# A change to a kernel

A Trainium2 kernel in raw Bass. Each change is traced through the code before it is run; then its result is given, and at the end why.

## The inputs

From the reference program:

~~~python
kernel_name = 'mk_recurrent_d1_jaxref_r4_831326'
_drawn_inputs = setup_inputs
def setup_inputs(seed: int=0):
    np.random.seed(seed)
    _w = jnp.asarray
    def _L0_attn_setup():
        import jax, jax.numpy as jnp
        import numpy as np
        from math import sqrt
        EMBED_DIM = 256
        NUM_HEADS = 16
        HEAD_DIM = EMBED_DIM // NUM_HEADS
        CAUSAL = True
        key = jax.random.key(seed)
        ks = jax.random.split(key, 5)
        B, S, E = (2, 512, EMBED_DIM)
        x = jax.random.normal(ks[0], (B, S, E), dtype=jnp.float32)
        scale = 1.0 / sqrt(E)
        Wq = jax.random.normal(ks[1], (E, E), dtype=jnp.float32) * scale
        Wk = jax.random.normal(ks[2], (E, E), dtype=jnp.float32) * scale
        Wv = jax.random.normal(ks[3], (E, E), dtype=jnp.float32) * scale
        Wo = jax.random.normal(ks[4], (E, E), dtype=jnp.float32) * scale
        return {'x': x, 'Wq': Wq, 'Wk': Wk, 'Wv': Wv, 'Wo': Wo}
    _L0_attn_in = _L0_attn_setup()
    def _L0_ffn_setup():
        import jax, jax.numpy as jnp
        import numpy as np
        DIM = 256
        HIDDEN = 768
        SCALE = 1.0 / 127.0
        def _dequant(w_int, dtype):
            return w_int.astype(dtype) * jnp.asarray(SCALE, dtype)
        key = jax.random.key(seed)
        k_x, k_g, k_u, k_d = jax.random.split(key, 4)
        x = jax.random.normal(k_x, (4, 512, DIM), dtype=jnp.float32)
        w_gate = jax.random.randint(k_g, (HIDDEN, DIM), -127, 128, dtype=jnp.int32)
        w_up = jax.random.randint(k_u, (HIDDEN, DIM), -127, 128, dtype=jnp.int32)
        w_down = jax.random.randint(k_d, (DIM, HIDDEN), -127, 128, dtype=jnp.int32)
        return {'x': x, 'w_gate': w_gate, 'w_up': w_up, 'w_down': w_down}
    _L0_ffn_in = _L0_ffn_setup()
    _d = {'L0_attn_x': _L0_attn_in['x'], 'L0_attn_Wq': _L0_attn_in['Wq'], 'L0_attn_Wk': _L0_attn_in['Wk'], 'L0_attn_Wv': _L0_attn_in['Wv'], 'L0_attn_Wo': _L0_attn_in['Wo'], 'L0_ffn_w_gate': _L0_ffn_in['w_gate'], 'L0_ffn_w_up': _L0_ffn_in['w_up'], 'L0_ffn_w_down': _L0_ffn_in['w_down']}
    _x0 = _d['L0_attn_x']
    _d['L0_attn_x'] = jax.random.normal(jax.random.fold_in(jax.random.key(seed), 1), (16, 512, 256), dtype=_x0.dtype)
    del _x0
    return _d
def setup_inputs(seed=0):
    import zlib
    import numpy as np
    out = dict(_drawn_inputs(seed))
    spreads = {}
    factors = {}
    for name, (base, spread) in spreads.items():
        noise = np.random.default_rng([zlib.crc32(name.encode()), seed]).standard_normal(out[name].shape)
        drawn = base * np.exp(spread * noise) if base else spread * noise
        out[name] = jnp.asarray(drawn.astype(out[name].dtype))
    for name, factor in factors.items():
        out[name] = (out[name] * factor).astype(out[name].dtype)
    return out
~~~

## The kernel

This version passes the check below.

~~~python
import concourse.bass as bass
from concourse import mybir
from contextlib import ExitStack
FP32, F32R, BF16, INT32 = mybir.dt.float32, mybir.dt.float32r, mybir.dt.bfloat16, mybir.dt.int32
ACT = mybir.ActivationFunctionType
ALU = mybir.AluOpType
AX = mybir.AxisListType
P = 128
B, S, E = 16, 512, 256
H = 16
D = E // H
F = 768
KT = E // P
FT = F // P
TT = S // P
PAIRS = H // 2
HALF = 2 * P
ROWS = 3 * D
MROW = ROWS
VW = D + 1
SCALE_W = 1.0 / 127.0
SCALE_S = 1.0 / D ** 0.5
EPS = 1e-5
MASKED = -3.0e38
SEG = [(0,), (1,), (2, 3)]
COUNT = dict(
    f_tr=KT, f_qk=4, f_v=2, f_gu=2 * FT, f_dn=TT, f_op=TT, f_mt=1, f_sm=44, f_st=48, f_pv=12,
    d_ln=3, d_rs=1, d_rc=2, d_xn=1, d_xh=KT, d_xl=KT, d_qh=4, d_ql=4, d_v=2, d_t=2 * FT, d_a=2 * FT, d_h=2 * FT,
    d_hh=2 * FT, d_hl=2 * FT, d_t2=TT, d_g=TT, d_y=TT, d_fin=TT, d_nmh=1, d_nml=1, d_sm=44, d_ex=48,
    d_mk=12, d_ov=4, d_on=2, d_oh=2, d_ol=2)
def maxima_banks():
    banks = []
    for first in (0, PAIRS // 2):
        for parity in (0, 1):
            for i, together in ((0, 4), (1, 2), (2, 1), (3, 1)):
                for j in range(first, first + PAIRS // 2, together):
                    banks.append((i, parity, range(j, j + together)))
    return banks
MAXIMA = maxima_banks()
def merge(a, b):
    out, ta, tb = [], sum(c for c, _ in a), sum(c for c, _ in b)
    i = j = 0
    ca = cb = 0.0
    while i < len(a) or j < len(b):
        if j >= len(b) or (i < len(a) and ca / ta <= cb / tb):
            ca += a[i][0]
            out.append(a[i])
            i += 1
        else:
            cb += b[j][0]
            out.append(b[j])
            j += 1
    return out
def attention_units():
    units = []
    for n in range(13):
        if n < 12:
            for c in range(4):
                units.append(((.22, .16, .22)[n % 3], ("st", 0, 4 * n + c)))
        if n:
            units.append(((1.0, .8, 1.0)[(n - 1) % 3], ("pv", 0, n - 1)))
        if n in (6, 7, 8, 10):
            units.append((0., ({6: "od", 7: "or", 8: "ob", 10: "on"}[n], 0, 0)))
    return units
def feed_forward_units(half, ahead):
    units = []
    for f in range(FT + 1):
        if f < FT:
            units.append((1.3, ("gu", ahead, half * FT + f)))
        if f:
            units.append((0., ("hs", ahead, half * FT + f - 1)))
    return units + [(2.0, ("dn", ahead, 2 * half + j)) for j in range(2)]
def next_batch_units():
    early = [(.5, ("tr", 1, 0)), (.5, ("tr", 1, 1)), (1.3, ("qk", 1, 0)), (1.3, ("qk", 1, 1)), (1.3, ("v", 1, 0)),
             (0., ("ls", 1, 0)), (1.3, ("qk", 1, 2)), (1.3, ("qk", 1, 3)), (1.3, ("v", 1, 1)), (0., ("ls", 1, 1)),
             (0., ("xc", 1, 0))]
    ffn = feed_forward_units(0, 1)
    maxima = [(.4, ("sm", 1, k)) for k in range(len(MAXIMA))]
    return early + ffn[:3] + merge(ffn[3:], maxima)
def schedule(last=True, current=True, following=True):
    second = feed_forward_units(1, 0)
    head = [(0., ("ld", 1, 0))] + second[:6]
    fill = [(0., ("ln", 1, 0)), (0., ("od", -1, 1))] + second[6:9] + [(0., ("or", -1, 1))] + second[9:12]
    fill += [(0., ("ob", -1, 1))] + second[12:] + [(0., ("on", -1, 1))] + next_batch_units()[:2]
    fill += [(.7, ("op", -1, j)) for j in range(TT)] + next_batch_units()[2:]
    units, n = [], 0
    for _, u in head + merge(attention_units(), fill) + [(0., ("mt", 1, 0))]:
        bank = None
        if u[0] in RELEASED:
            bank = n % 3
            n += 1
        if {-1: last, 0: current, 1: following}[u[1]]:
            units.append((*u, bank))
    return units
RELEASED = dict(tr="d_xl", qk="d_ql", v="d_v", gu="d_h", dn="d_g", op="d_y", mt="d_nml")
def build(nc, x, wqT, wkT, wvT, woT, wgT, wuT, wdT, out, scratch_qk, scratch_o, scratch_r):
    with ExitStack() as ctx:
        def sb(name, shape, dt=FP32):
            return ctx.enter_context(nc.sbuf_tensor(name, shape, dt))
        def bank(name):
            return ctx.enter_context(nc.psum_tensor(name, [P, 512], FP32))
        def sem(name):
            return ctx.enter_context(nc.semaphore(name))
        W = {w: [sb(f"w{w}_{part}", [P, k, n]) for part in ("hi", "lo")]
             for w, k, n in (("k", KT, E), ("q", KT, E), ("v", KT, E), ("g", KT, F), ("u", KT, F), ("d", FT, E), ("o", KT, E))}
        X = [sb(f"x{i}", [P, TT, E]) for i in range(2)]
        XIN = sb("x_in", [P, TT, E])
        XN = sb("xn", [P, TT, E])
        STATS = sb("stats", [P, TT, 6])
        MV = sb("mv", [P, TT, 2])
        VAR = sb("var", [P, TT])
        RSTD = sb("rstd", [P, TT])
        MINUS_HALF = sb("minus_half", [P, TT])
        XT = [sb(f"xt_{part}", [P, KT, S]) for part in ("hi", "lo")]
        QKP = [sb(f"qk_{part}", [P, 2, S]) for part in ("hi", "lo")]
        QS = [sb(f"q_stack{i}", [P, PAIRS, S]) for i in range(2)]
        KS = [sb(f"k_stack{i}", [P, PAIRS, S]) for i in range(2)]
        V = [sb(f"v{i}", [P, TT, H, VW]) for i in range(2)]
        MX = sb("row_max", [P, 64])
        NM = [sb(f"neg_max_{part}", [64, P]) for part in ("hi", "lo")]
        PR = sb("probs", [P, 2, 4, 512])
        O = sb("o", [P, 2, S])
        OC = sb("o_compact", [P, S])
        SUMS = sb("sums", [64, 64])
        RSUMS = sb("sum_reciprocals", [64, 64])
        RDEN = sb("o_reciprocals", [P, S])
        OT = [sb(f"o_{part}", [P, KT, S]) for part in ("hi", "lo")]
        T = sb("tanh", [P, 2, HALF])
        HF = sb("h", [P, 2, HALF])
        HT = [sb(f"h_{part}", [P, FT, HALF]) for part in ("hi", "lo")]
        T2 = sb("tanh_out", [P, E])
        GATES = sb("gates", [P, 2, TT, E])
        G = [GATES[:, i, :, :] for i in range(2)]
        Y = sb("y", [P, 2, E])
        IDF = sb("identity", [P, P])
        IDB = sb("identity_bf16", [P, P], BF16)
        MASK = sb("causal_mask", [P, 4, P], BF16)
        ZERO = sb("zeros", [P, 512], BF16)
        MISC = [bank(f"misc{i}") for i in range(3)]
        SMB = [bank(f"maxima{i}") for i in range(2)]
        STB = [bank(f"scores{i}") for i in range(2)]
        PVB = bank("values")
        sems = {name: sem(name) for name in COUNT}
        s_const, s_fixed, s_passed = sem("s_const"), sem("s_fixed"), sem("s_passed")
        s_w = {w: sem(f"s_w{w}") for w in W}
        c_wf, c_wh, c_wl = sem("c_wf"), sem("c_wh"), sem("c_wl")
        s_xc, s_sum, s_rst = sem("s_xc"), sem("s_sum"), sem("s_rst")
        s_x, s_out, s_m = sem("s_x"), sem("s_out"), sem("s_m")
        s_qkst = [sem(f"s_qkst{i}") for i in range(2)]
        s_stack = {w: sem(f"s_stack_{w}") for w in "kq"}
        s_ost = [sem(f"s_ost{i}") for i in range(2)]
        s_oc = [sem(f"s_oc{i}") for i in range(2)]
        def r(ap):
            return ap.bitcast(F32R)
        def nth(name, beta, k):
            return beta * COUNT[name] + k + 1
        def wait(e, s, value, apart=False):
            if isinstance(value, int) and value <= 0:
                return
            e.wait_ge(s, value)
            if (apart or e is nc.sync) and not isinstance(value, int):
                e.sem_inc(s_passed, 1)
        def after(e, name, beta, k, apart=False):
            wait(e, sems[name], nth(name, beta, k), apart)
        def signal(ins, name):
            ins.then_inc(sems[name], 1)
        def parts_product(dst, lhs, rhs, start, stop):
            todo = [(0, 0), (0, 1), (1, 0)]
            for j, (a, b) in enumerate(todo):
                last = nc.tensor.matmul(dst, r(lhs[a]), r(rhs[b]), start=start and j == 0, stop=stop and j == 2)
            return last
        def u_ld(en, e, beta, par, k, bank, prev):
            if en == "sp":
                after(e, "d_xn", beta - 1, 0)
                wait(e, s_xc, 16 * beta)
                e.dma_start(XIN[:], x[beta].rearrange("(t p) e -> p t e", p=P)).then_inc(s_x, 16)
        def u_xc(en, e, beta, par, k, bank, prev):
            if en == "sp":
                wait(e, s_out, 32 * (beta - 1))
                wait(e, s_x, 16 * (beta + 1))
                e.dma_start(X[par][:], XIN[:]).then_inc(s_xc, 16)
        def u_ln(en, e, beta, par, k, bank, prev):
            if en == "dve":
                wait(e, s_x, 16 * (beta + 1))
                for t in range(TT):
                    last = e.bn_stats(STATS[:, t, :], XIN[:, t, :])
                signal(last, "d_ln")
                after(e, "d_ln", beta, 0, apart=True)
                for t in range(TT):
                    last = e.bn_aggr(MV[:, t, :], STATS[:, t, :])
                signal(last, "d_ln")
                after(e, "d_ln", beta, 1)
                signal(e.tensor_scalar_add(VAR[:], MV[:, :, 1], EPS), "d_ln")
                after(e, "d_rs", beta, 0)
                after(e, "f_tr", beta - 1, KT - 1)
                for t in range(TT):
                    last = e.tensor_scalar(XN[:, t, :], XIN[:, t, :], MV[:, t, 0:1], RSTD[:, t:t + 1],
                                           ALU.subtract, ALU.mult)
                signal(last, "d_xn")
            elif en == "pool":
                after(e, "d_ln", beta, 2)
                signal(e.tensor_tensor(RSTD[:], VAR[:], MINUS_HALF[:], ALU.pow), "d_rs")
        def u_tr(en, e, beta, par, k, bank, prev):
            if en == "pe":
                after(e, "d_xn", beta, 0)
                prev(e)
                for t in range(TT):
                    last = e.transpose(bank[:, t * P:(t + 1) * P], XN[:, t, k * P:(k + 1) * P], IDF[:])
                signal(last, "f_tr")
            elif en == "act":
                after(e, "f_tr", beta, k)
                signal(e.activation(r(XT[0][:, k, :]), bank[:], ACT.Copy), "d_xh")
            elif en == "dve":
                after(e, "d_xh", beta, k)
                signal(e.tensor_tensor(r(XT[1][:, k, :]), bank[:], XT[0][:, k, :], ALU.subtract), "d_xl")
        def u_qk(en, e, beta, par, k, bank, prev):
            w, m = "kkqq"[k], k % 2
            if en == "pe":
                after(e, "d_xl", beta, KT - 1)
                prev(e)
                for t in range(KT):
                    last = parts_product(bank[:], [part[:, t, m * P:(m + 1) * P] for part in W[w]],
                                         [part[:, t, :] for part in XT], t == 0, t == KT - 1)
                signal(last, "f_qk")
            elif en == "act":
                after(e, "f_qk", beta, k)
                wait(e, s_qkst[m], 64 * beta + 32 * (k // 2))
                signal(e.activation(r(QKP[0][:, m, :]), bank[:], ACT.Copy), "d_qh")
            elif en == "dve":
                after(e, "d_qh", beta, k)
                signal(e.tensor_tensor(r(QKP[1][:, m, :]), bank[:], QKP[0][:, m, :], ALU.subtract), "d_ql")
            elif en == "sp":
                wait(e, s_stack[w], 96 * beta)
                after(e, "d_ql", beta, k)
                for part in range(2):
                    e.dma_start(scratch_qk[k // 2, part, m * P:(m + 1) * P, :], QKP[part][:, m, :])\
                     .then_inc(s_qkst[m], 16)
        def u_ls(en, e, beta, par, k, bank, prev):
            if en == "sp":
                for m in range(2):
                    wait(e, s_qkst[m], 64 * beta + 32 * (k + 1))
                stack, order = ((KS[par], (0, 0, 1)), (QS[par], (0, 1, 0)))[k]
                for slot, part in enumerate(order):
                    rows = scratch_qk[k, part].rearrange("(pair parity d) s -> parity d pair s", parity=2, d=D)
                    for parity in range(2):
                        at = 64 * parity + D * slot
                        e.dma_start(stack[at:at + D, :, :], rows[parity]).then_inc(s_stack["kq"[k]], 16)
        def u_v(en, e, beta, par, k, bank, prev):
            if en == "pe":
                prev(e)
                for j in range(2):
                    t = 2 * k + j
                    for kt in range(KT):
                        last = parts_product(bank[:, j * E:(j + 1) * E], [part[:, kt, t * P:(t + 1) * P] for part in XT],
                                             [part[:, kt, :] for part in W["v"]], kt == 0, kt == KT - 1)
                signal(last, "f_v")
            elif en == "act":
                after(e, "f_v", beta, k)
                for j in range(2):
                    last = e.activation(V[par][:, 2 * k + j, :, 0:D],
                                        bank[:, j * E:(j + 1) * E].rearrange("p (h d) -> p h d", d=D), ACT.Copy)
                signal(last, "d_v")
        def u_gu(en, e, beta, par, k, bank, prev):
            half, f = divmod(k, FT)
            slot = k % 2
            if en == "pe":
                prev(e)
                for j, w in enumerate("gu"):
                    for kt in range(KT):
                        last = parts_product(bank[:, j * HALF:(j + 1) * HALF],
                                             [part[:, kt, f * P:(f + 1) * P] for part in W[w]],
                                             [part[:, kt, half * HALF:(half + 1) * HALF] for part in XT],
                                             kt == 0, kt == KT - 1)
                signal(last, "f_gu")
            elif en == "act":
                after(e, "f_gu", beta, k)
                after(e, "d_h", beta, k - 2)
                signal(e.activation(T[:, slot, :], bank[:, 0:HALF], ACT.Tanh, scale=0.5 * SCALE_W), "d_t")
            elif en == "dve":
                after(e, "d_t", beta, k)
                signal(e.scalar_tensor_tensor(out=T[:, slot, :], in0=T[:, slot, :], scalar=1.0, in1=bank[:, 0:HALF],
                                              op0=ALU.add, op1=ALU.mult), "d_a")
                after(e, "d_a", beta, k)
                after(e, "d_hl", beta, k - 2)
                signal(e.scalar_tensor_tensor(out=HF[:, slot, :], in0=bank[:, HALF:2 * HALF],
                                              scalar=0.5 * SCALE_W * SCALE_W, in1=T[:, slot, :],
                                              op0=ALU.mult, op1=ALU.mult), "d_h")
        def u_hs(en, e, beta, par, k, bank, prev):
            f, slot = k % FT, k % 2
            if en == "act":
                after(e, "d_h", beta, k)
                signal(e.activation(r(HT[0][:, f, :]), HF[:, slot, :], ACT.Copy), "d_hh")
            elif en == "pool":
                after(e, "d_hh", beta, k)
                signal(e.tensor_tensor(r(HT[1][:, f, :]), HF[:, slot, :], HT[0][:, f, :], ALU.subtract), "d_hl")
        def u_dn(en, e, beta, par, k, bank, prev):
            half, j = divmod(k, 2)
            if en == "pe":
                after(e, "d_hl", beta, half * FT + FT - 1)
                prev(e)
                for f in range(FT):
                    last = parts_product(bank[:, 0:E], [part[:, f, j * P:(j + 1) * P] for part in HT],
                                         [part[:, f, :] for part in W["d"]], f == 0, f == FT - 1)
                signal(last, "f_dn")
            elif en == "act":
                after(e, "f_dn", beta, k)
                after(e, "d_g", beta, k - 1)
                signal(e.activation(T2[:], bank[:, 0:E], ACT.Tanh, scale=0.5 * SCALE_W), "d_t2")
            elif en == "dve":
                after(e, "d_t2", beta, k)
                signal(e.scalar_tensor_tensor(out=G[par][:, k, :], in0=T2[:], scalar=1.0, in1=bank[:, 0:E],
                                              op0=ALU.add, op1=ALU.mult), "d_g")
        def u_sm(en, e, beta, par, k, bank, prev):
            i, parity, pairs = MAXIMA[k]
            keys, n = P * (i + 1), len(pairs)
            low = 64 * parity
            scores = SMB[k % 2][:, 0:n * keys].rearrange("p (n t) -> p n t", n=n)
            if en == "pe":
                if k == 0:
                    for w in "kq":
                        wait(e, s_stack[w], 96 * (beta + 1))
                after(e, "d_sm", beta, k - 2)
                for j, pair in enumerate(pairs):
                    nc.tensor.matmul(scores[:, j, :], r(QS[par][low:low + ROWS, pair, i * P:(i + 1) * P]),
                                     r(KS[par][low:low + ROWS, pair, 0:keys]), start=j == 0, stop=False,
                                     skip_group_check=True)
                last = nc.tensor.matmul(scores[:, :, i * P:keys], IDB[:], MASK[:, 0:n, :], start=False, stop=True,
                                        skip_group_check=True)
                signal(last, "f_sm")
            elif en == "dve":
                after(e, "f_sm", beta, k)
                at = parity * 32 + pairs[0] * 4 + i
                signal(e.tensor_reduce(MX[:, at:at + 4 * (n - 1) + 1:4], scores, axis=AX.X, op=ALU.max), "d_sm")
        def u_mt(en, e, beta, par, k, bank, prev):
            if en == "pe":
                prev(e)
                after(e, "d_sm", beta, len(MAXIMA) - 1, apart=True)
                signal(e.transpose(bank[0:64, 0:P], MX[:], IDF[:]), "f_mt")
            elif en == "act":
                after(e, "f_mt", beta, 0)
                wait(e, s_m, 64 * beta)
                signal(e.activation(r(NM[0][:]), bank[0:64, 0:P], ACT.Copy, scale=-1.0), "d_nmh")
            elif en == "dve":
                after(e, "d_nmh", beta, 0)
                signal(e.scalar_tensor_tensor(out=r(NM[1][:]), in0=bank[0:64, 0:P], scalar=-1.0, in1=NM[0][:],
                                              op0=ALU.mult, op1=ALU.subtract), "d_nml")
            elif en == "sp":
                after(e, "d_nml", beta, 0)
                for parity in range(2):
                    for part in range(2):
                        row = 64 * parity + MROW + part
                        e.dma_start(QS[par][row:row + 1, :, :].rearrange("o a (i s) -> o (a i) s", i=TT),
                                    NM[part][32 * parity:32 * parity + 32, :]).then_inc(s_m, 16)
        def segment_offsets(seg):
            at = 0
            for j in SEG[seg]:
                yield j, at, S - j * P
                at += S - j * P
        def u_st(en, e, beta, par, k, bank, prev):
            g, rest = divmod(k, 12)
            seg, c = divmod(rest, 4)
            n = 3 * g + seg
            head = 4 * g + c
            low, pair = 64 * (head % 2), head // 2
            width = sum(w for _, _, w in segment_offsets(seg))
            if en == "pe":
                if k == 0:
                    wait(e, s_m, 64 * (beta + 1))
                after(e, "d_ex", beta, k - 2)
                for j, at, w in segment_offsets(seg):
                    last = nc.tensor.matmul(STB[k % 2][:, at:at + w], r(KS[par][low:low + ROWS + 2, pair, j * P:(j + 1) * P]),
                                            r(QS[par][low:low + ROWS + 2, pair, j * P:S]), start=True, stop=True)
                signal(last, "f_st")
            elif en == "act":
                if c == 0:
                    after(e, "f_pv", beta, n - 2)
                after(e, "f_st", beta, k)
                signal(e.activation(PR[:, n % 2, c, 0:width], STB[k % 2][:, 0:width], ACT.Exp, scale=SCALE_S), "d_ex")
            elif en == "pool" and c == 3:
                after(e, "d_ex", beta, k, apart=True)
                tiles = len(SEG[seg])
                diag = PR[:, n % 2, :, :].rearrange("p c (b s) -> p c b s", s=HALF)[:, :, 0:tiles, 0:P]
                signal(e.affine_select(out=diag, in_=diag, compare_op=ALU.is_ge, fill=0.0, base=0,
                                       pattern=[[0, 4], [0, tiles], [1, P]], channel_multiplier=-1), "d_mk")
        def u_pv(en, e, beta, par, k, bank, prev):
            g, seg = divmod(k, 3)
            if en == "pe":
                if k == 0:
                    after(e, "d_v", beta, 1)
                if seg == 0:
                    after(e, "d_ov", beta, g - 1)
                after(e, "d_mk", beta, k)
                for j, at, w in segment_offsets(seg):
                    for c in range(4):
                        last = nc.tensor.matmul(PVB[32 * c:32 * c + VW, j * P:S], V[par][:, j, 4 * g + c, :],
                                                PR[:, k % 2, c, at:at + w], start=j == 0, stop=j == TT - 1)
                signal(last, "f_pv")
            elif en == "act" and seg == 2:
                wait(e, s_ost[g % 2], 32 * beta + 16 * (g // 2))
                after(e, "f_pv", beta, k)
                signal(e.activation(O[:, g % 2, :], PVB[:], ACT.Copy), "d_ov")
            elif en == "sp" and seg == 2:
                wait(e, s_oc[g // 2], 32 * beta)
                after(e, "d_ov", beta, g)
                e.dma_start(scratch_o[g * P:(g + 1) * P, :], O[:, g % 2, :]).then_inc(s_ost[g % 2], 16)
        def heads8(k):
            return scratch_o[k * 2 * P:(k + 1) * 2 * P, :].rearrange("(h r) s -> h r s", r=32)
        def u_od(en, e, beta, par, k, bank, prev):
            if en == "sp":
                for m in range(2):
                    wait(e, s_ost[m], 32 * beta + 16 * (k + 1))
                after(e, "d_ol", beta, k - 1)
                e.dma_start(SUMS[:], heads8(k)[:, D, :].rearrange("h (a s) -> h a s", s=64)).then_inc(s_sum, 16)
                e.dma_start(OC[:], heads8(k)[:, 0:D, :]).then_inc(s_oc[k], 16)
        def u_or(en, e, beta, par, k, bank, prev):
            if en == "dve":
                wait(e, s_sum, 32 * beta + 16 * (k + 1))
                signal(e.reciprocal(RSUMS[:], SUMS[:]), "d_rc")
            elif en == "sp":
                after(e, "d_rc", beta, k)
                e.dma_start(scratch_r[k].rearrange("h (a s) -> (h a) s", s=64), RSUMS[:]).then_inc(s_rst, 16)
        def u_ob(en, e, beta, par, k, bank, prev):
            if en == "sp":
                wait(e, s_rst, 32 * beta + 16 * (k + 1))
                e.dma_start(RDEN[:], scratch_r[k].rearrange("h (o s) -> h o s", o=1).to_broadcast([8, D, S])).then_inc(s_oc[k], 16)
        def u_on(en, e, beta, par, k, bank, prev):
            if en == "pool":
                wait(e, s_oc[k], 32 * (beta + 1))
                signal(e.tensor_tensor(OC[:], OC[:], RDEN[:], ALU.mult), "d_on")
            elif en == "act":
                after(e, "d_on", beta, k)
                signal(e.activation(r(OT[0][:, k, :]), OC[:], ACT.Copy), "d_oh")
            elif en == "dve":
                after(e, "d_oh", beta, k)
                signal(e.tensor_tensor(r(OT[1][:, k, :]), OC[:], OT[0][:, k, :], ALU.subtract), "d_ol")
        def u_op(en, e, beta, par, k, bank, prev):
            if en == "pe":
                after(e, "d_ol", beta, 1)
                prev(e)
                for kt in range(KT):
                    last = parts_product(bank[:, 0:E], [part[:, kt, k * P:(k + 1) * P] for part in OT],
                                         [part[:, kt, :] for part in W["o"]], kt == 0, kt == KT - 1)
                signal(last, "f_op")
            elif en == "dve":
                after(e, "f_op", beta, k)
                after(e, "d_fin", beta, max(k - 2, -1))
                signal(e.scalar_tensor_tensor(out=Y[:, k % 2, :], in0=bank[:, 0:E], scalar=0.5 * SCALE_W, in1=G[par][:, k, :],
                                              op0=ALU.mult, op1=ALU.mult), "d_y")
            elif en == "pool":
                after(e, "d_y", beta, k)
                if k == 0:
                    wait(e, s_xc, 16 * (beta + 1))
                signal(e.tensor_tensor(X[par][:, k, :], Y[:, k % 2, :], X[par][:, k, :], ALU.add), "d_fin")
            elif en == "sp" and k % 2:
                after(e, "d_fin", beta, k)
                e.dma_start(out[beta].rearrange("(t p) e -> p t e", p=P)[:, k - 1:k + 1, :],
                            X[par][:, k - 1:k + 1, :]).then_inc(s_out, 16)
        UNIT = dict(ld=u_ld, ln=u_ln, tr=u_tr, qk=u_qk, ls=u_ls, v=u_v, gu=u_gu, hs=u_hs, dn=u_dn, sm=u_sm,
                    mt=u_mt, st=u_st, pv=u_pv, od=u_od, ob=u_ob, on=u_on, op=u_op, xc=u_xc)
        UNIT["or"] = u_or
        def step(en, e, b, parity, units, users):
            for kind, ahead, k, n in units:
                def prev(e, n=n):
                    if n in users:
                        last, last_ahead, last_k = users[n]
                        after(e, RELEASED[last], b + last_ahead, last_k)
                UNIT[kind](en, e, b + ahead, (parity + ahead) % 2, k, None if n is None else MISC[n], prev)
                if n is not None:
                    users[n] = (kind, ahead, k)
            return {n: (kind, ahead - 1, k) for n, (kind, ahead, k) in users.items()}
        def run(en, e):
            users = step(en, e, -1, 1, schedule(last=False, current=False), {})
            if en in ("act", "sp"):
                wait(e, c_wl, len(W))
            users = step(en, e, 0, 0, schedule(last=False), users)
            with e.Fori(0, (B - 2) // 2) as pair:
                b = 2 * pair + 1
                after_one = step(en, e, b, 1, schedule(), dict(users))
                step(en, e, b + 1, 0, schedule(), after_one)
            users = step(en, e, B - 1, 1, schedule(following=False), users)
            step(en, e, B, 0, schedule(current=False, following=False), users)
        stage_p = PR[:].rearrange("p a b c -> p (a b c)")
        stage_g = GATES[:].rearrange("p a t e -> p (a t e)")
        WEIGHTS = [
            ("k", wkT, stage_p[:, 0:512], 0), ("q", wqT, stage_p[:, 512:1024], 0), ("v", wvT, stage_p[:, 1024:1536], 0),
            ("g", wgT, stage_p[:, 1536:3072], 0), ("u", wuT, stage_g[:, 0:1536], 0),
            ("o", woT, stage_p[:, 3072:3584], 0), ("d", wdT, stage_p[:, 0:1536], 3)]
        print("SBUF left", nc.sbuf_bytes_remaining)
        block = ctx.enter_context(nc.Block())
        @block.gpsimd
        def _(e):
            e.memset(IDF[:], 0.0).then_inc(s_const, 1)
            e.memset(IDB[:], 0.0).then_inc(s_const, 1)
            e.memset(MASK[:], 0.0).then_inc(s_const, 1)
            e.memset(ZERO[:], 0.0).then_inc(s_const, 1)
            e.memset(MINUS_HALF[:], -0.5).then_inc(s_const, 1)
            e.wait_ge(s_const, 5)
            for m in (IDF, IDB):
                e.affine_select(out=m[:], in_=m[:], compare_op=ALU.not_equal, fill=1.0, base=0,
                                pattern=[[-1, P]], channel_multiplier=1).then_inc(s_const, 1)
            e.affine_select(out=MASK[:], in_=MASK[:], compare_op=ALU.is_ge, fill=MASKED, base=0,
                            pattern=[[0, 4], [-1, P]], channel_multiplier=1).then_inc(s_const, 1)
            for stack in KS:
                e.memset(stack[:], 1.0).then_inc(s_const, 1)
            for v in V:
                e.memset(v[:], 1.0).then_inc(s_const, 1)
            run("pool", e)
        @block.sync
        def _(e):
            for w, src, stage, free in WEIGHTS:
                wait(e, c_wl, free)
                dst = stage if src.dtype == FP32 else stage.bitcast(INT32)
                e.dma_start(dst.rearrange("p (t n) -> p t n", t=src.shape[0] // P),
                            src.rearrange("(t p) n -> p t n", p=P)).then_inc(s_w[w], 16)
            e.wait_ge(s_const, 12)
            run("sp", e)
            e.wait_ge(s_out, 32 * B)
        @block.scalar
        def _(e):
            for n, (w, src, stage, _) in enumerate(WEIGHTS):
                if src.dtype == FP32:
                    e.wait_ge(s_w[w], 16)
                else:
                    e.wait_ge(c_wf, "gud".index(w) + 1)
                e.activation(r(W[w][0][:]).rearrange("p t n -> p (t n)"), stage, ACT.Copy).then_inc(c_wh, 1)
            e.wait_ge(s_const, 12)
            run("act", e)
        @block.vector
        def _(e):
            for n, (w, src, stage, _) in enumerate(WEIGHTS):
                e.wait_ge(s_w[w], 16)
                if src.dtype != FP32:
                    e.tensor_copy(stage, stage.bitcast(INT32)).then_inc(c_wf, 1)
                e.wait_ge(c_wh, n + 1)
                e.tensor_tensor(r(W[w][1][:]).rearrange("p t n -> p (t n)"), stage,
                                W[w][0][:].rearrange("p t n -> p (t n)"), ALU.subtract).then_inc(c_wl, 1)
            run("dve", e)
        @block.tensor
        def _(e):
            e.wait_ge(s_const, 12)
            nc.tensor.matmul(PVB[:], ZERO[:, 0:P], ZERO[:], start=True, stop=True).then_inc(s_fixed, 1)
            e.wait_ge(c_wl, len(W))
            run("pe", e)
_IN = [("x", "L0_attn_x"), ("wqT", "L0_attn_Wq"), ("wkT", "L0_attn_Wk"), ("wvT", "L0_attn_Wv"), ("woT", "L0_attn_Wo"),
       ("wgT", "L0_ffn_w_gate"), ("wuT", "L0_ffn_w_up"), ("wdT", "L0_ffn_w_down")]
def kernel(**inputs):
    import numpy as np
    import concourse.bacc as bacc
    from concourse.bass_utils import run_bass_kernel_spmd
    nc = bacc.Bacc("TRN2", target_bir_lowering=False, num_devices=1, dynamic_dma_scratch_size=1024)
    arrays, args = {}, []
    for name, source in _IN:
        a = np.asarray(inputs[source])
        a = np.ascontiguousarray(a if name == "x" else a.T)
        arrays[name] = a
        args.append(nc.dram_tensor(name, a.shape, mybir.dt.from_np(a.dtype), kind="ExternalInput").ap())
    out = nc.dram_tensor("out", [B, S, E], FP32, kind="ExternalOutput").ap()
    scratch_qk = nc.dram_tensor("scratch_qk", [2, 2, E, S], FP32).ap()
    scratch_o = nc.dram_tensor("scratch_o", [H * 32, S], FP32).ap()
    scratch_r = nc.dram_tensor("scratch_r", [KT, 8, S], FP32).ap()
    build(nc, *args, out, scratch_qk, scratch_o, scratch_r)
    r = run_bass_kernel_spmd(nc, [arrays], core_ids=[0])
    return r.results[0]["out"]
~~~

## The check

Each version is built for the chip and then run in the instruction-level simulator with its race detector on. The run must end, and the outputs must be finite and agree with the reference within bounds. A version can fail by a data race, a semaphore race, a deadlock, NaN or inf, wrong values, a read of memory that it has not written, or a refusal by the build. The simulator fills memory that was never written with NaN and refuses most reads of bytes that still belong to an earlier tile. The race detector takes semaphore waits and drains, with what follows from them, as order. Queue order serves between TensorE's matmuls and transposes, except in the row-tile case below; on another engine it does not order a compute instruction's write after an earlier compute instruction's read, whatever the distance. It also counts as data races, when nothing orders them, two engines on one PSUM bank and 32-partition quadrant, reads included; two matmuls from different row tiles of one tiling mode into one bank and quadrant; and two Pool instructions in which different Q7 cores both read or both write the same 16 partitions, the cores being counted from each operand's start partition. A wait on an engine's compute instruction covers its earlier compute instructions. Most reads of SBUF or PSUM bytes last written under another tensor's name are refused, padding included.

## Change 1, to the kernel above

~~~diff
--- before.py
+++ after.py
@@ -62,29 +62,27 @@
         if n in (6, 7, 8, 10):
             units.append((0., ({6: "od", 7: "or", 8: "ob", 10: "on"}[n], 0, 0)))
     return units
-def feed_forward_units(half, ahead):
+def gated(ahead, first, last):
     units = []
-    for f in range(FT + 1):
-        if f < FT:
-            units.append((1.3, ("gu", ahead, half * FT + f)))
-        if f:
-            units.append((0., ("hs", ahead, half * FT + f - 1)))
-    return units + [(2.0, ("dn", ahead, 2 * half + j)) for j in range(2)]
-def next_batch_units():
-    early = [(.5, ("tr", 1, 0)), (.5, ("tr", 1, 1)), (1.3, ("qk", 1, 0)), (1.3, ("qk", 1, 1)), (1.3, ("v", 1, 0)),
-             (0., ("ls", 1, 0)), (1.3, ("qk", 1, 2)), (1.3, ("qk", 1, 3)), (1.3, ("v", 1, 1)), (0., ("ls", 1, 1)),
-             (0., ("xc", 1, 0))]
-    ffn = feed_forward_units(0, 1)
+    for k in range(first, last):
+        units.append((1.3, ("gu", ahead, k)))
+        if k > 0:
+            units.append((0., ("hs", ahead, k - 1)))
+    return units
+def schedule(last=True, current=True, following=True):
+    def one(kind, ahead, k, cost=0.):
+        return [(cost, (kind, ahead, k))]
+    fill = one("ld", 1, 0) + one("od", -1, 1) + gated(0, 8, 10) + one("or", -1, 1) + one("la", 1, 0)
+    fill += gated(0, 10, 11) + one("ob", -1, 1) + gated(0, 11, 12) + one("lb", 1, 0) + one("hs", 0, 11)
+    fill += one("tr", 1, 0, .5) + one("tr", 1, 1, .5) + one("on", -1, 1)
+    fill += one("qk", 1, 0, 1.3) + one("qk", 1, 1, 1.3) + one("ls", 1, 0) + one("dn", 0, 2, 2.) + one("qk", 1, 2, 1.3)
+    fill += one("qk", 1, 3, 1.3) + one("ls", 1, 1) + one("xc", 1, 0) + one("dn", 0, 3, 2.) + one("v", 1, 0, 1.3) + one("v", 1, 1, 1.3)
+    fill += [u for j in range(TT) for u in one("op", -1, j, .7)] + gated(1, 0, 2)
     maxima = [(.4, ("sm", 1, k)) for k in range(len(MAXIMA))]
-    return early + ffn[:3] + merge(ffn[3:], maxima)
-def schedule(last=True, current=True, following=True):
-    second = feed_forward_units(1, 0)
-    head = [(0., ("ld", 1, 0))] + second[:6]
-    fill = [(0., ("ln", 1, 0)), (0., ("od", -1, 1))] + second[6:9] + [(0., ("or", -1, 1))] + second[9:12]
-    fill += [(0., ("ob", -1, 1))] + second[12:] + [(0., ("on", -1, 1))] + next_batch_units()[:2]
-    fill += [(.7, ("op", -1, j)) for j in range(TT)] + next_batch_units()[2:]
+    ffn = gated(1, 2, 6) + one("hs", 1, 5) + one("dn", 1, 0, 2.) + one("dn", 1, 1, 2.)
+    fill += merge(maxima, ffn) + one("mt", 1, 0) + one("gu", 1, 6, 1.3) + gated(1, 7, 8)
     units, n = [], 0
-    for _, u in head + merge(attention_units(), fill) + [(0., ("mt", 1, 0))]:
+    for _, u in merge(attention_units(), fill):
         bank = None
         if u[0] in RELEASED:
             bank = n % 3
@@ -179,7 +177,7 @@
                 wait(e, s_out, 32 * (beta - 1))
                 wait(e, s_x, 16 * (beta + 1))
                 e.dma_start(X[par][:], XIN[:]).then_inc(s_xc, 16)
-        def u_ln(en, e, beta, par, k, bank, prev):
+        def u_la(en, e, beta, par, k, bank, prev):
             if en == "dve":
                 wait(e, s_x, 16 * (beta + 1))
                 for t in range(TT):
@@ -191,15 +189,17 @@
                 signal(last, "d_ln")
                 after(e, "d_ln", beta, 1)
                 signal(e.tensor_scalar_add(VAR[:], MV[:, :, 1], EPS), "d_ln")
+            elif en == "pool":
+                after(e, "d_ln", beta, 2)
+                signal(e.tensor_tensor(RSTD[:], VAR[:], MINUS_HALF[:], ALU.pow), "d_rs")
+        def u_lb(en, e, beta, par, k, bank, prev):
+            if en == "dve":
                 after(e, "d_rs", beta, 0)
                 after(e, "f_tr", beta - 1, KT - 1)
                 for t in range(TT):
                     last = e.tensor_scalar(XN[:, t, :], XIN[:, t, :], MV[:, t, 0:1], RSTD[:, t:t + 1],
                                            ALU.subtract, ALU.mult)
                 signal(last, "d_xn")
-            elif en == "pool":
-                after(e, "d_ln", beta, 2)
-                signal(e.tensor_tensor(RSTD[:], VAR[:], MINUS_HALF[:], ALU.pow), "d_rs")
         def u_tr(en, e, beta, par, k, bank, prev):
             if en == "pe":
                 after(e, "d_xn", beta, 0)
@@ -455,7 +455,7 @@
                 after(e, "d_fin", beta, k)
                 e.dma_start(out[beta].rearrange("(t p) e -> p t e", p=P)[:, k - 1:k + 1, :],
                             X[par][:, k - 1:k + 1, :]).then_inc(s_out, 16)
-        UNIT = dict(ld=u_ld, ln=u_ln, tr=u_tr, qk=u_qk, ls=u_ls, v=u_v, gu=u_gu, hs=u_hs, dn=u_dn, sm=u_sm,
+        UNIT = dict(ld=u_ld, la=u_la, lb=u_lb, tr=u_tr, qk=u_qk, ls=u_ls, v=u_v, gu=u_gu, hs=u_hs, dn=u_dn, sm=u_sm,
                     mt=u_mt, st=u_st, pv=u_pv, od=u_od, ob=u_ob, on=u_on, op=u_op, xc=u_xc)
         UNIT["or"] = u_or
         def step(en, e, b, parity, units, users):
@@ -485,7 +485,6 @@
             ("k", wkT, stage_p[:, 0:512], 0), ("q", wqT, stage_p[:, 512:1024], 0), ("v", wvT, stage_p[:, 1024:1536], 0),
             ("g", wgT, stage_p[:, 1536:3072], 0), ("u", wuT, stage_g[:, 0:1536], 0),
             ("o", woT, stage_p[:, 3072:3584], 0), ("d", wdT, stage_p[:, 0:1536], 3)]
-        print("SBUF left", nc.sbuf_bytes_remaining)
         block = ctx.enter_context(nc.Block())
         @block.gpsimd
         def _(e):
~~~

### Trace

1. The diff in order.
 - `feed_forward_units` and `next_batch_units` go. `gated(ahead, first, last)` emits `gu` k, then `hs` k-1.
 - `schedule` is rewritten. `fill` holds `ld`, `od -1 1`, `gu` 8-11 of the current batch, `la`, `lb`, `tr`, `qk`, `ls`, `dn` 2-3, `xc`, `v`, `op -1`, then the next batch's `gu` 0-7, maxima, `dn` 0-1 and `mt`. No separate head or tail remains. This moves uses of MISC banks 0-2, XT, HT, HF, G, OT, X and semaphores `s_out`, `s_xc`, `d_*`.
 - `u_ln` becomes `u_la` (stats, VAR, RSTD) and `u_lb` (XN write).
 - `UNIT` gains `la` and `lb`.
 - The print line goes.

2. Completeness of the feed-forward units. `gated(1,0,2)` gives gu0, gu1, hs0. `gated(1,2,6)` gives gu2, hs1, up to gu5, hs4, and hs5 follows. Then come gu6, gu7, hs6. The following step has gu8, hs7, gu9, hs8, gu10, hs9, gu11, hs10, hs11. That is 12 `gu` and 12 `hs`, equal to `2 * FT`. `dn` 0, 1, 2, 3 and all other kinds keep their counts, so `nth` stays aligned.

3. Can `gu` block on a later `hs`? DVE in `gu` k waits `after(e, "d_hl", beta, k - 2)`. hs k-2 precedes gu k everywhere: hs5 is before gu6 and gu7, and hs6 is before gu8 in the next step. No cycle there.

4. XT and HT overwrites. The next batch's `tr` 0 follows gu11 on PE, and ACT writes XT only after `f_tr`; matmuls complete in program order by the Trainium skill's "TensorE: Matmul & The Clock Gate", so the reads of gu11 are over. hs6 writes HT slot 0 after `d_h` 6, which rests on `f_gu` 6, issued after `dn` 1. hs0 of the next batch rests on `f_gu` 0, issued after `dn 0 3`. Both close.

5. MISC banks. The released units are 2 `tr`, 4 `qk`, 2 `v`, 12 `gu`, 4 `dn`, 4 `op`, 1 `mt`: 29. The last three are `mt` (index 26, bank 2), `gu` 6 (27, bank 0) and `gu` 7 (28, bank 1), all with ahead 1. `users` therefore carries the same entries into every full step, including round the `Fori`. Each `prev` waits for the final reader of its bank.

6. G. `dn` 0 of the next batch writes the G half that `op -1` reads, both on DVE. The released units after op3 are gu0, gu1, gu2; gu2 has `prev` = op3 and makes PE wait for `d_y` 3. The later `f_dn` then carries that order through ACT's `d_t2` to DVE. Closed.

7. The LayerNorm split. `la` waits `s_x`, then sets `d_ln` three times. Pool waits `d_ln` 2 and sets `d_rs`. `lb` waits `d_rs` and the previous batch's `f_tr`. MV is rewritten only after `s_x`, whose `ld` waited for `d_xn` of the previous batch. The neighbours `gu` 10, `ob`, `gu` 11 between them need nothing from `lb`. Operands and engines are as before the split. Closed.

8. OT. `on 0 0` sits at attention n = 10 and overwrites OT column 0, which `op -1` reads. Fill cost before `op` is 5.2 + 1.0 + 5.2 + 4 + 2.6 = 18.0 and the total is 52.8, so `op` ends near 39 per cent. pv5, which feeds `od 0 0`, begins near 10.28 / 20.8 = 49 per cent. The chain `f_pv`, `d_ov`, `s_ost`, `s_oc`, `d_on` covers the `op` matmuls. Closed.

9. X and the output. `u_xc` on SP has `wait(e, s_out, 32 * (beta - 1))`, then the copy of XIN into X. `u_op` on SP, for k = 1 and 3, has `e.dma_start(out[beta]...)...then_inc(s_out, 16)`, so each batch adds 32. Question: are the increments that `xc` needs issued before it on SP? In `fill` the order is `one("ls", 1, 1) + one("xc", 1, 0) + one("dn", 0, 3, 2.) + ... ` and only then `one("op", -1, j, .7)`. `merge` keeps the order inside each list. Before the change, `op` preceded `next_batch_units()[2:]`, which held `xc`.

10. The trips by hand.
 - Step -1: `xc` has beta 0 and value -32, skipped.
 - Step 0: `xc` has beta 1 and value 0, skipped. `op -1` is filtered out by `last=False`, so `s_out` stays 0.
 - First loop trip, pair = 0, b = 1: `xc` has beta 2 and the wait is an expression worth 32*(2-1) = 32. The output of batch 0 comes from `op -1` in this same step, with beta 0, later on the same SP stream. `s_out` is 0 at the wait.
 - A middle trip, b = 7: 32*7 = 224 is needed, while batches 0 to 6 must have stored; batch 6's stores are again later in the same step.
 - Last loop step, b = 14: 448 is needed, with batch 13's stores after it.

11. Can another engine raise `s_out`? Its only `then_inc` is in the `sp` branch of `u_op`. SP executes its stream in order and blocks on `wait_ge`, so it never reaches `op` k = 1. PE, DVE and Pool can go on for a while, but the store is not theirs. The wait is a self-block on SP, met on every schedule.

12. Does something fail before it? Steps -1 and 0 run without the `op` units. QKP reuse waits on `s_qkst`, the stacks on `s_stack` and PE order. PR staging is protected by `wait(e, c_wl, len(W))` on ACT before step 0. `mt` before gu6 rewrites NM only after `s_m`, and its DMA rows 48-49 (and 112-113) of QS are not read by the maxima matmuls over `ROWS`. No race appears in those steps.

13. Weighing: the reordered feed-forward work closes, while `xc` ahead of `op -1` on SP leaves a wait for 32 that only a later SP instruction can satisfy. The forecast is a hang in the first loop step, certain on every schedule.

Verdict before the run: it deadlocks (chance of passing: 2 in 100).

### Result

The version deadlocked.

~~~text
DeadlockException: Deadlock detected!
simulate(): machine quiescent with 11 timeline(s) still parked — deadlock:
  Core 0: SP waits for an instruction of its own.
  The program has branches, so an instruction said to be still to come may never run.
  Core 0: SP is stuck at I-732 (EventSemaphore, just before kernel.py:179): s_out (Sem154) is 0 and must be >= 32. SP I-750 (DMACopy, kernel.py:456) would add 16, but comes 7 instructions after this wait, on the same engine; 7 more instructions would add to it.
  Core 0: PL is stuck at I-262 (EventSemaphore, just before kernel.py:383): d_ex (Sem131) is 82 and must be >= 84. ACT I-1332 (Activation, kernel.py:378) adds 1 on each pass of its loop, and ACT is stuck in that loop at I-1629; 143 more instructions would add to it.
  Core 0: DVE is stuck at I-2895 (Reciprocal, kernel.py:418): s_sum (Sem151) is 32 and must be >= 48. SP I-646 (DMACopy, kernel.py:413) adds 16 on each pass of its loop, and SP is stuck in that loop at I-732; 6 more instructions would add to it.
  Core 0: ACT is stuck at I-1629 (Activation, kernel.py:378): f_st (Sem108) is 82 and must be >= 83. PE I-4516 (Matmult, kernel.py:371) a
~~~

## Trying a fix

Step 9 found it: SP is stuck at I-732, just before kernel.py:179, with s_out (Sem154) at 0 against 32, while SP's own I-750 would add 16 later. The repair places xc behind op 3 in fill; lowering the count would let XIN overwrite an X half not yet stored.

~~~diff
--- before.py
+++ after.py
@@ -77,6 +77,6 @@
     fill += one("tr", 1, 0, .5) + one("tr", 1, 1, .5) + one("on", -1, 1)
     fill += one("qk", 1, 0, 1.3) + one("qk", 1, 1, 1.3) + one("ls", 1, 0) + one("dn", 0, 2, 2.) + one("qk", 1, 2, 1.3)
-    fill += one("qk", 1, 3, 1.3) + one("ls", 1, 1) + one("xc", 1, 0) + one("dn", 0, 3, 2.) + one("v", 1, 0, 1.3) + one("v", 1, 1, 1.3)
-    fill += [u for j in range(TT) for u in one("op", -1, j, .7)] + gated(1, 0, 2)
+    fill += one("qk", 1, 3, 1.3) + one("ls", 1, 1) + one("dn", 0, 3, 2.) + one("v", 1, 0, 1.3) + one("v", 1, 1, 1.3)
+    fill += [u for j in range(TT) for u in one("op", -1, j, .7)] + one("xc", 1, 0) + gated(1, 0, 2)
     maxima = [(.4, ("sm", 1, k)) for k in range(len(MAXIMA))]
     ffn = gated(1, 2, 6) + one("hs", 1, 5) + one("dn", 1, 0, 2.) + one("dn", 1, 1, 2.)
~~~

Both stores of the earlier batch now precede the copy on SP, so the wait for 32 * (beta - 1) can be met. The next ld still waits for s_xc, which keeps XIN whole, and op needs only the copy made two steps earlier. The move has zero cost and takes no MISC bank, so merge and the bank numbers stay. The remaining risk is a race in the reordered feed-forward or attention work that the hang hid; every wait traced points to an earlier unit, so a pass is likely. Chance of passing: 87 in 100.

The patched version passed the check.

The pass confirms that `xc` behind op 3 ends the hang and that no race hid behind it under this check; the patched version was not run on a chip. It cures the fault: the wait and the reordering stay, and only the early place of the copy, which no loop step could use, is given up. The forecast's "every wait traced points to an earlier unit" is too wide: many point to another engine's part of the same unit, as ACT's on `f_tr` in `tr`.

## Why change 1 failed

The deciding rule comes from the code: SP runs one in-order stream and only its own stores raise `s_out`, so a wait for `s_out` there can be met only by stores placed before it. Before the change, `fill` put the four `op` units ahead of `next_batch_units()[2:]`, which held `xc`. A chip would hang too (not run): the Trainium skill's "Debugging Trainium Hangs" lists an unsatisfiable set of semaphore waits as a cause.

The trace in hindsight. The forecast was right. Step 9 decided it by asking whether the stores that `xc` needs stand before it on SP; steps 10 and 11 completed it with the values -32, 0, 32 and the sole incrementer. Recounted: 29 released units, fill total 52.8, 18.0 before `op`, pv5 at 10.28 of 20.8, needs of 224 at b = 7 and 448 at b = 14. Step 7 lists the units between `la` and `lb` without `hs` 9 and `hs` 10, which leaves its conclusion intact. The result confirms step 13's first loop step: `d_ex` at 82 is 48 for batch 0 plus 34 in batch 1. The patched version, which differs only in the place of `xc`, supports the closings in steps 2 to 8.

To carry over. When units are reordered in a schedule that every engine replays, compare each wait with the place of the instructions that raise its semaphore wherever the move changed their order. On the same engine they must come first; on another engine they must not depend, through any chain of waits, on something behind the wait. Begin with the first step where the waited value is above zero.
